# A change to a kernel

A Trainium2 kernel in raw Bass. Each change is traced through the code before it is run; then its result is given, and at the end why.

## The inputs

From the reference program:

~~~python
kernel_name = 'mk_gnn_preln_d4_gnn_r32_98f1df'
~~~

The reference program's inputs, by name, type and shape:

~~~text
x: float32 [50000, 64]
src: int32 [50000]
dst: int32 [50000]
edge_attr_64: float32 [50000, 64]
edge_weight: float32 [50000]
edge_weight1: float32 [50000, 1]
L0_gnn_W_f: float32 [192, 64]
L0_gnn_b_f: float32 [64]
L0_gnn_W_s: float32 [192, 64]
L0_gnn_b_s: float32 [64]
L1_gnn_W1: float32 [129, 64]
L1_gnn_b1: float32 [64]
L1_gnn_W2: float32 [64, 64]
L1_gnn_b2: float32 [64]
L2_gnn_W1l: float32 [64, 320]
L2_gnn_b1l: float32 [320]
L2_gnn_W1r: float32 [64, 320]
L2_gnn_b1r: float32 [320]
L2_gnn_att1: float32 [5, 64]
L2_gnn_bias1: float32 [64]
L2_gnn_W2l: float32 [64, 320]
L2_gnn_b2l: float32 [320]
L2_gnn_W2r: float32 [64, 320]
L2_gnn_b2r: float32 [320]
L2_gnn_att2: float32 [5, 64]
L2_gnn_bias2: float32 [64]
L2_gnn_Wfc: float32 [64, 64]
L2_gnn_bfc: float32 [64]
L3_gnn_W: float32 [64, 64]
L3_gnn_b: float32 [64]
L3_gnn_gamma: float32 [64]
L3_gnn_beta: float32 [64]
~~~

## The kernel

This version passes the check below. Parts that the changes do not touch are left out, as marked.

~~~python
from contextlib import ExitStack
import concourse.bass as bass
from concourse import mybir
F32 = mybir.dt.float32
BF16 = mybir.dt.bfloat16
I32 = mybir.dt.int32
ALU = mybir.AluOpType
ACT = mybir.ActivationFunctionType
AX = mybir.AxisListType
ds = bass.ds
P = 128
N = 50000
E = 50000
C = 64
# ... lines 15 to 19 left out
BLK = 4
PAIRS = TILES // (2 * BLK)
WIN = 2
NB = TILES // BLK
UN = 4
RINGS = 4
LEAD = 6
# ... lines 27 to 33 left out
MOVED = 128
# ... lines 35 to 67 left out
def loop(eng, n, body, peel=1):
# ... lines 69 to 72 left out
def need(eng, sem, count):
    if not (isinstance(count, int) and count <= 0):
        eng.wait_ge(sem, count)
# ... lines 76 to 166 left out
def setup(nc, io, S):
# ... lines 168 to 171 left out
    with Phase(nc) as ctx:
# ... lines 173 to 210 left out
        b0, cut, whole = sb("b0", [3, 2 * C]), sb("cut", [3, 3, 2 * C]), sb("whole", [3, 2 * C])
# ... lines 212 to 281 left out
        with nc.Block() as block:
# ... lines 283 to 475 left out
            def _(pe):
# ... lines 477 to 489 left out
                for c in range(4):
                    for n, row in enumerate((upto, hi, far_upto)):
                        mm = nc.tensor.matmul(turned_col[0:CT, n, c:c + 1], row[0:1, c * CT:(c + 1) * CT], ones[0:1, 0:1], start=True, stop=True)
                mm.then_inc(s_ends, 1)
# ... lines 494 to 496 left out
                for n, left in enumerate((None, wide_diff)):
                    for c in range(4):
                        mm = nc.tensor.matmul(counted[:, n, :], ones[0:CT, :] if left is None else left[:, c, :], passed[:, c, :],
                                              start=(c == 0), stop=(c == 3))
                mm.then_inc(s_ends, 1)
# ... lines 502 to 514 left out
        def sb(name, shape, deep=DEEP):
# ... lines 516 to 651 left out
def node_tables(nc, S):
# ... lines 653 to 655 left out
    with Phase(nc) as ctx:
# ... lines 657 to 659 left out
        def sb(n, shape, deep=DEEP):
            return [ctx.enter_context(nc.sbuf_tensor(f"{n}_{name}_{k}", shape, F32)) for k in range(deep)]
# ... lines 662 to 665 left out
        abp = [ctx.enter_context(nc.psum_tensor(f"abp_{name}_{b}", [P, 2, 4, 2 * C], F32)) for b in range(2)]
# ... lines 667 to 674 left out
        with nc.Block() as block:
# ... lines 676 to 742 left out
            def _(pe):
# ... lines 744 to 751 left out
                def multiply(g):
                    for b, (first, count) in enumerate(PARTS):
                        pe.wait_ge(n_hT, 2 * g + b + 1)
                        need(pe, n_ab, 2 * (g - 1) + b + 1)
                        for j in range(count):
                            for half in range(2):
                                mm = nc.tensor.matmul(abp[b][:, half, j, :], hT[g % TWO][SIDES[half], (first + j) * P:(first + j + 1) * P],
                                                      wab[SIDES[half], :], start=True, stop=True)
                        mm.then_inc(n_prod, 1)
                for g in range(G + 1):
                    if g < G:
                        turn(g)
                    if g >= 1:
                        multiply(g - 1)
# ... lines 766 to 773 left out
def blocks(eng, body, lead=LEAD, unroll=UN):
    for n in range(lead):
        body(n, n, 0)
    with eng.Fori(0, (NB - lead) // unroll) as i:
        for u in range(lead, lead + unroll):
            body(i * unroll + u, u, i)
def has(n, least):
    return not (isinstance(n, int) and n < least)
class NodeSums:
    def __init__(self, nc, S, ctx, name, width, on_act=BLK, picks_on_act=0, deep=RINGS):
        self.nc, self.S, self.width, self.on_act, self.picked_first, self.deep = nc, S, width, on_act, BLK - picks_on_act, deep
# ... lines 785 to 791 stand in the diff
        self.picked_too = ctx.sem(f"picked_too_{name}") if picks_on_act else None
    def hot(self, act, n, u):
        hot = self.hots[u % self.deep]
        need(act, self.summed, BLK * (n - self.deep + 1))
        for t in range(self.on_act):
            ins = self.nc.scalar.activation(hot[:, t, :], self.S["iota_n"][:, 0:P], ACT.Abs, scale=-1.0,
# ... lines 798 to 800 left out
        ours = hot[:, 0:self.on_act, :]
        self.nc.scalar.activation(ours, ours, ACT.Relu, scale=-1.0, bias=1.0).then_inc(self.hot_ready, 1)
    def match(self, dve, n, u):
        count = BLK - self.on_act
        need(dve, self.summed, BLK * (n - self.deep + 1))
        self.nc.vector.tensor_tensor(self.hots[u % self.deep][:, self.on_act:BLK, :], wide(self.S["iota_n"][:, 0:P], 1, count),
                                     wide(self.S["rel"][:, ds(n * BLK + self.on_act, count)], 2, P), ALU.is_equal).then_inc(self.matched, 1)
    def pick(self, dve, n, u, m):
        tiles = slice(0, self.picked_first)
        need(dve, self.summed, BLK * (n - 1))
        self.nc.vector.tensor_tensor(self.split[u % 2][:, tiles, :, :], wide(m[:, tiles, :], 2, WIN),
                                     wide(self.S["part_of"][:, ds(n * BLK, self.picked_first), :], 3, self.width), ALU.mult).then_inc(self.picked, 1)
    def pick_too(self, act, n, u, m):
        need(act, self.summed, BLK * (n - 1))
        for t in range(self.picked_first, BLK):
            for w in range(WIN):
                ins = self.nc.scalar.activation(self.split[u % 2][:, t, w, :], m[:, t, :], ACT.Copy, scale=self.S["part_of"][:, ds(n * BLK + t, 1), w])
        ins.then_inc(self.picked_too, 1)
    def multiply(self, pe, n, u):
# ... lines 820 to 847 stand in the diff
        self.table = table
        def sb(n, shape, count, dt=F32):
            return [ctx.enter_context(nc.sbuf_tensor(f"{n}_{name}_{k}", shape, dt)) for k in range(count)]
        self.near, self.relb, self.hotT = sb("near", [P, BLK, WIN, C], RINGS), sb("relb", [P, BLK * P], RINGS, BF16), sb("hotT", [P, WIN, BLK * P], 2)
        self.left, self.far = sb("left", [P, 1], RING, I32), sb("far", [P, 1], RING)
# ... lines 853 to 859 left out
    def turns(self, eng, body):
        n = eng.value_load(self.S["extra_n"][0:1, 1:2], min_val=1, max_val=EXTRA // RING)
        with eng.Fori(1, n + 1) as i:
# ... lines 863 to 869 left out
        def body(i):
            for k in range(RING):
                pool.wait_ge(self.left_ready[k], 2 * i)
                pool.wait_ge(self.rest_out[k], 16 * i)
                self.nc.gpsimd.tensor_tensor(self.spare[k][:, :], self.S["iota_p"][:, 0:1], self.S["iota_p"][:, 0:1], ALU.add).then_inc(self.asked[k], 1)
                self.nc.gpsimd.indirect_dma_start(out=self.rest[k], out_offset=None, in_=self.table[0:(TILES + 1) * P, :],
                                                  in_offset=bass.IndirectOffsetOnAxis(ap=self.left[k][:, 0:1], axis=0)).then_inc(self.rest_in[k], 16)
        self.turns(pool, body)
    def mask_rest(self, dve):
        def body(i):
            a = self.tiles(dve, i, 0, TILES - 1)
            for k in range(RING):
                self.nc.vector.tensor_copy(self.left[k][:, :], self.S["dst_i"][:, ds(a[k], 1)]).then_inc(self.left_ready[k], 1)
                self.nc.vector.tensor_scalar(self.far[k][:, :], self.S["ahead"][:, ds(a[k], 1)], float(WIN * P), None,
# ... lines 884 to 895 left out
        def body(i):
            a = self.tiles(sp, i, 1, TILES + EXTRA - 1)
            for k in range(RING):
                sp.wait_ge(self.masked[k], i)
                sp.dma_start(self.S["rest_d"][:, ds(a[k], 1), :].rearrange("p a c -> p (a c)"), self.rest[k]).then_inc(self.rest_out[k], 16)
            for k in range(RING):
                sp.wait_ge(self.rest_out[k], 16 * i + 16)
# ... lines 903 to 912 left out
    def load(self, sp, n, u):
# ... lines 914 to 919 left out
        for t in range(BLK):
            sp.dma_start(self.near[k][:, t, :, :], self.table[ds(first[t], WIN * P), :].rearrange("(p w) c -> p w c", w=WIN)).then_inc(self.near_in[k], 16)
# ... lines 922 to 925 left out
    def hot(self, dve, n, u, i):
        dve.wait_ge(self.relb_in[u % RINGS], 16 * (i + u // RINGS + 1))
        need(dve, self.z_used, n - 1)
        for w in range(WIN):
            ins = self.nc.vector.tensor_scalar(self.hotT[u % 2][:, w, :], self.relb[u % RINGS][:, :], self.S["iota_p"][:, w:w + 1], None, ALU.is_equal)
        ins.then_inc(self.hotT_ready, 1)
    def turn(self, pe, n, u, i, zTp, gathered, step=2, between=None):
# ... lines 933 to 936 left out
        for r in range(0, BLK, step):
# ... lines 938 to 941 left out
            for w in range(WIN):
                for t in range(r, r + step):
                    cols = slice(t * P, (t + 1) * P)
                    mm = self.nc.tensor.matmul(zTp[SIDES[1 - t % 2], cols], self.near[k][:, t, w, :], self.hotT[u % 2][:, w, cols], start=False,
                                               stop=(w == WIN - 1), skip_group_check=True)
        mm.then_inc(self.z_used, 1)
class NearTerms:
    def __init__(self, nc, S, ctx, name, source, dest, z, z_used, width):
        self.nc, self.S, self.z, self.z_used = nc, S, z, z_used
        self.source, self.dest = source, dest
        def sb(n, shape, count, dt=F32):
            return [ctx.enter_context(nc.sbuf_tensor(f"{n}_{name}_{k}", shape, dt)) for k in range(count)]
        self.near, self.relb, self.hotT = sb("near", [P, BLK, WIN, width], RINGS), sb("relb", [P, BLK * P], RINGS, BF16), sb("hotT", [P, WIN, BLK * P], 2)
# ... lines 955 to 971 left out
        def body(i):
            for k in range(RING):
                pool.wait_ge(self.left_ready[k], 4 * i)
                pool.wait_ge(self.far_out[k], 16 * i)
                self.nc.gpsimd.tensor_tensor(self.spare[k][:, :], self.S["iota_p"][:, 0:1], self.S["iota_p"][:, 0:1], ALU.add).then_inc(self.asked[k], 1)
                for rows, table, at in ((self.ours, self.source, self.from_i), (self.theirs, self.dest, self.to_i)):
                    self.nc.gpsimd.indirect_dma_start(out=rows[k], out_offset=None, in_=table[:, :],
                                                      in_offset=bass.IndirectOffsetOnAxis(ap=at[k][:, 0:1], axis=0)).then_inc(self.far_in[k], 16)
# ... lines 980 to 1007 left out
        def body(i):
            for k in range(RING):
                sp.wait_ge(self.joined[k], i)
                sp.dma_start(self.source[ds(i * (RING * P) + (TILES + 1 - RING + k) * P, P), :], self.ours[k]).then_inc(self.far_out[k], 16)
            for k in range(RING):
                sp.wait_ge(self.far_out[k], 16 * i + 16)
# ... lines 1014 to 1025 left out
    def load(self, sp, n, u):
# ... lines 1027 to 1032 left out
        for t in range(BLK):
            sp.dma_start(self.near[k][:, t, :, :], self.dest[ds(first[t], WIN * P), :].rearrange("(p w) c -> p w c", w=WIN)).then_inc(self.near_in[k], 16)
    def arrived(self, eng, u, i):
        eng.wait_ge(self.near_in[u % RINGS], 16 * BLK * (i + u // RINGS + 1))
    def hot(self, dve, n, u, i):
        dve.wait_ge(self.relb_in[u % RINGS], 16 * (i + u // RINGS + 1))
        need(dve, self.z_used, n - 1)
        for w in range(WIN):
            ins = self.nc.vector.tensor_scalar(self.hotT[u % 2][:, w, :], self.relb[u % RINGS][:, :], self.S["iota_p"][:, w:w + 1], None, ALU.is_equal)
        ins.then_inc(self.hotT_ready, 1)
def staggered(eng, lag, first, then, between=None):
    for n in range(LEAD):
# ... lines 1045 to 1047 left out
    with eng.Fori(0, (NB - LEAD) // UN) as i:
        for u in range(LEAD, LEAD + UN):
            first(i * UN + u, u)
            then(i * UN + u - lag, u - lag)
# ... lines 1052 to 1055 left out
def gated_edges(nc, io, S):
    h_d, m_rows, ident = S["h_d"], S["m_d"][:, 0:TILES * C].rearrange("p (b c) -> p b c", c=C), S["ident"]
    LAST_E = E - (NB - 1) * BLK * P
    with Phase(nc) as ctx:
# ... lines 1060 to 1062 left out
        def ring(n, shape, count=RINGS):
            return [ctx.enter_context(nc.sbuf_tensor(f"{n}_{name}_{k}", shape, F32)) for k in range(count)]
        def ps(n, shape, count=2):
            return [ctx.enter_context(nc.psum_tensor(f"{n}_{name}_{k}", shape, F32)) for k in range(count)]
# ... lines 1067 to 1070 left out
        sums = NodeSums(nc, S, ctx, name, C, on_act=2, deep=2)
# ... lines 1072 to 1077 left out
        near = NearRows(nc, S, ctx, name, h_d, z, z_used)
        with nc.Block() as block:
            @block.gpsimd
            def _(pool):
                near.fetch_rest(pool)
                near.gather(pool, gathered)
            @block.sync
            def _(sp):
                near.store_rest(sp)
                blocks(sp, lambda n, u, i: near.load(sp, n, u))
            @block.tensor
            def _(pe):
                def turn(n, u, i):
# ... lines 1091 to 1098 left out
                    near.turn(pe, n, u, i, zTp, gathered, BLK, turn_att)
                def project(n, u):
# ... lines 1101 to 1111 left out
                                         skip_group_check=True)
                    for t in range(BLK):
                        rows, q = slice(t % 2 * C, (t % 2 + 1) * C), t // 2
                        mm = nc.tensor.matmul(pre[k][:, t % 2, q, :], aT[k][rows, q * P:(q + 1) * P], S["w0a"][rows, :], start=False, stop=True,
                                              skip_group_check=True)
# ... lines 1117 to 1127 stand in the diff
                def store(n, u):
                    act.wait_ge(m_ready, n + 1)
                    act.dma_start(m_rows[:, ds(n * BLK, BLK), :], m[u % RINGS][:, :, :]).then_inc(m_out[u % RINGS], 16)
                def fetch(n, u):
                    k = u % RINGS
                    need(act, att_used, n - RINGS + 1)
                    if isinstance(n, int) and n == NB - 1:
# ... lines 1135 to 1146 left out
                def gates(n, u):
# ... lines 1148 to 1158 left out
                    act.wait_ge(f_step, 2 * n + 2)
                    for t in range(BLK):
                        nc.scalar.activation(sg[k][:, t, :], ef[k][:, t, :], ACT.Exp, scale=-1.0,
                                             bias=S["gate"][:, ds(n * BLK + t, 1)]).then_inc(sg_ready, 1)
                def body(n, u, i):
# ... lines 1164 to 1174 stand in the diff
                    fetch(n, n)
                for n in range(LEAD):
                    body(n, n, 0)
                with act.Fori(0, (NB - LEAD) // UN - 1) as i:
                    for u in range(LEAD, LEAD + UN):
# ... lines 1180 to 1188 stand in the diff
            @block.vector
            def _(dve):
                for k in range(RINGS):
                    ms = nc.vector.memset(att[k][:, :, :], 0.0)
                ms.then_inc(s_blank, 1)
                near.mask_rest(dve)
                def message(n, u):
                    k = u % 2
                    dve.wait_ge(sg_ready, (BLK + 1) * n + 1)
                    for half in range(2):
                        part = by_half(ln[k])[:, half]
                        nc.vector.scalar_tensor_tensor(out=part, in0=pre[k][:, half, 0:2, C:2 * C], scalar=0.0, in1=part,
                                                       op0=ALU.max, op1=ALU.add).then_inc(soft_ready, 1)
                    dve.wait_ge(sg_ready, (BLK + 1) * (n + 1))
                    dve.wait_ge(soft_ready, 2 * (n + 1))
                def finish_message(n, u, r):
                    need(dve, m_out[u % RINGS], 16 * r)
                    nc.vector.tensor_tensor(m[u % RINGS][:, :, :], ln[u % 2][:, :, :], sg[u % 2][:, :, :], ALU.mult).then_inc(m_ready, 1)
                def pick(n, u):
# ... lines 1208 to 1235 stand in the diff
    with Phase(nc) as ctx:
        name = "e1"
        def sem(n):
            return ctx.sem(f"{n}_{name}")
        def ring(n, shape, count=RINGS, dt=F32):
            return [ctx.enter_context(nc.sbuf_tensor(f"{n}_{name}_{k}", shape, dt)) for k in range(count)]
        def one(n, shape, dt=F32):
            return ring(n, shape, 1, dt)[0]
        def ps(n, shape, count=2):
            return [ctx.enter_context(nc.psum_tensor(f"{n}_{name}_{k}", shape, F32)) for k in range(count)]
# ... lines 1246 to 1248 left out
        sums = NodeSums(nc, S, ctx, name, C)
# ... lines 1250 to 1258 left out
        near = NearTerms(nc, S, ctx, name, h_d, S["g_d"], z, z_used, C)
        with nc.Block() as block:
            @block.gpsimd
            def _(pool):
                nc.gpsimd.iota(iota_hi[:, :], pattern=[[1, TILES]], base=-TILES // 2, channel_multiplier=0,
                               allow_small_or_imprecise_dtypes=True).then_inc(s_iota, 1)
                near.fetch_far(pool)
                near.gather(pool, gathered)
            @block.sync
            def _(sp):
                ew = io["edge_weight1"].rearrange("n a -> a n")
                ew_rows = ew[0, 0:(NB - 1) * BLK * P].rearrange("(n r h e) -> n r h e", r=2, h=2, e=P)
                def load(n, u):
                    k = u % RINGS
                    near.load(sp, n, u)
                    sp.dma_start(aux[k][:, :, :], ew_rows[ds(n, 1)].rearrange("n r h e -> (n h) r e")).then_inc(aux_in[k], 32)
                def load_last(n, u):
                    k, r0 = u % RINGS, n * BLK * P
                    near.load(sp, n, u)
                    sp.dma_start(aux[k][:, 0, :], io["edge_weight1"][r0:r0 + 2 * P, :].rearrange("(h e) a -> h (e a)", h=2)).then_inc(aux_in[k], 16)
                    sp.dma_start(aux[k][0:1, 1, 0:LAST_E - 2 * P], ew[:, r0 + 2 * P:E]).then_inc(aux_in[k], 16)
                near.store_far(sp)
                sp.wait_ge(s_blank, 1)
                for n in range(LEAD):
                    load(n, n)
                with sp.Fori(0, (NB - LEAD) // UN - 1) as i:
                    for u in range(LEAD, LEAD + UN):
                        load(i * UN + u, u)
                for n in range(NB - UN, NB):
                    (load if n < NB - 1 else load_last)(n, n)
            @block.tensor
            def _(pe):
                def turn(n, u, i):
# ... lines 1292 to 1299 left out
                    near.arrived(pe, u, i)
                    pe.wait_ge(near.hotT_ready, n + 1)
                    for q in range(2):
                        for w in range(WIN):
                            for t in (2 * q, 2 * q + 1):
                                mm = nc.tensor.matmul(up[SIDES[t % 2], q * P:(q + 1) * P], near.near[k][:, t, w, :],
                                                      near.hotT[u % 2][:, w, t * P:(t + 1) * P], start=False, stop=(w == WIN - 1), skip_group_check=True)
                    mm.then_inc(z_used, 1)
                def second(n, u):
# ... lines 1309 to 1312 left out
                    for q in range(2):
                        mm = nc.tensor.matmul(to[:, 2 * q:2 * q + 2, :].rearrange("p h c -> p (h c)"), uT[u % 2][:, q * P:(q + 1) * P], S["w1b"][:, :],
                                              start=False, stop=True, skip_group_check=True)
                    mm.then_inc(mp_ready, 1)
                def degrees(n, u):
                    pe.wait_ge(lo_hi, n + 1)
                    for t in range(BLK):
                        mm = nc.tensor.matmul(count[:, :], hot_lo[u % 2][:, t, :], hot_hi[u % 2][:, t, :],
                                              start=(isinstance(n, int) and n == 0 and t == 0), stop=False, skip_group_check=True)
                    mm.then_inc(counted, 1)
                def body(n, u, i):
                    turn(n, u, i)
                    if has(n, 1):
                        second(n - 1, u + 1)
                        degrees(n - 1, u + 1)
                    if has(n, 2):
                        sums.multiply(pe, n - 2, u + UN - 2)
                blocks(pe, body)
                second(NB - 1, NB - 1)
                degrees(NB - 1, NB - 1)
                for n in range(NB - 2, NB):
                    sums.multiply(pe, n, n)
# ... lines 1335 to 1338 left out
            def _(act):
                def store(n, u):
                    act.wait_ge(m_ready, n + 1)
                    act.dma_start(m_rows[:, ds(n * BLK, BLK), :], m[u % RINGS][:, :, :]).then_inc(m_out[u % RINGS], 16)
# ... lines 1343 to 1347 left out
                def body(n, u, i):
                    k = u % 2
                    if has(n, 1):
                        sums.hot(act, n - 1, u + UN - 1)
# ... lines 1352 to 1354 left out
                    if has(n, 1):
                        take(n - 1, u + UN - 1, i + (u - 1) // RINGS)
                    if has(n, 2):
                        store(n - 2, u + 2)
                blocks(act, body)
                sums.hot(act, NB - 1, NB - 1)
                take(NB - 1, NB - 1, (NB - 1) // RINGS)
                for n in range(NB - 2, NB):
                    store(n, n)
# ... lines 1364 to 1366 left out
            def _(dve):
# ... lines 1368 to 1384 left out
                near.join_far(dve)
# ... lines 1386 to 1389 left out
                        nc.vector.tensor_scalar(hot_lo[u % 2][:, t, :], iota_lo[:, :], lof[:, at], None, ALU.is_equal)
                        ins = nc.vector.tensor_scalar(hot_hi[u % 2][:, t, :], iota_hi[:, :], hif[:, at], None, ALU.is_equal)
                    ins.then_inc(lo_hi, 1)
                def message(n, u):
                    dve.wait_ge(m_ready, n + 1)
# ... lines 1395 to 1410 stand in the diff
                nc.vector.tensor_copy(S["deg_out"][:, :], count[:, :])
def copied_edges(nc, S):
    m_rows = S["m_d"][:, 0:TILES * C].rearrange("p (b c) -> p b c", c=C)
    with Phase(nc) as ctx:
        name = "e3"
        z = [ctx.enter_context(nc.sbuf_tensor(f"z_{name}_{k}", [P, BLK, C], F32)) for k in range(RINGS)]
        sums = NodeSums(nc, S, ctx, name, C)
        gathered, stored = ([ctx.sem(f"{n}_{name}_{k}") for k in range(RINGS)] for n in ("gathered", "stored"))
        s_clear = ctx.sem(f"s_clear_{name}")
        with nc.Block() as block:
# ... lines 1421 to 1432 left out
            def _(sp):
                def body(n, u, i):
                    k = u % RINGS
                    sp.wait_ge(gathered[k], 16 * BLK * (i + u // RINGS + 1))
                    sp.dma_start(m_rows[:, ds(n * BLK, BLK), :], z[k][:, :, :]).then_inc(stored[k], 16)
                blocks(sp, body)
# ... lines 1439 to 1441 left out
            def _(pe):
                def body(n, u, i):
                    sums.multiply(pe, n, u)
                blocks(pe, body)
            @block.vector
            def _(dve):
                nc.vector.memset(S["acc"][:, 0:(TILES + 1) * C], 0.0).then_inc(s_clear, 1)
                def pick(n, u, i):
                    dve.wait_ge(gathered[u % RINGS], 16 * BLK * (i + u // RINGS + 1))
                    sums.pick(dve, n, u, z[u % RINGS])
# ... lines 1452 to 1461 stand in the diff
                    sums.hot(act, n, u)
                blocks(act, body)
def extra_pass(nc, S, which):
    width = {2: AW, 3: C + H}.get(which, C)
    m_rows = S["m_d"][:, 0:TILES * width].rearrange("p (b c) -> p b c", c=width)
    sums_to = S["acc_h"][:, :, 0:width] if which in (2, 3) else S["acc3"]
    with Phase(nc) as ctx:
        name = f"r{which}"
        m = [ctx.enter_context(nc.sbuf_tensor(f"m_{name}_{k}", [P, width], F32)) for k in range(RING)]
        at = [ctx.enter_context(nc.sbuf_tensor(f"at_{name}_{k}", [P, 1], F32)) for k in range(RING)]
        hot = [ctx.enter_context(nc.sbuf_tensor(f"hot_{name}_{k}", [P, WIN * P], F32)) for k in range(RING)]
        part = [ctx.enter_context(nc.psum_tensor(f"part_{name}_{k}", [P, WIN, width], F32)) for k in range(RING)]
        m_in, at_ready, hot_ready, summed, added = (
            [ctx.sem(f"{n}_{name}_{k}") for k in range(RING)] for n in ("m_in", "at_ready", "hot_ready", "summed", "added"))
        def all_turns(eng, body):
            n = eng.value_load(S["extra_n"][0:1, 0:1], min_val=1, max_val=EXTRA // RING)
            with eng.Fori(1, n + 1) as i:
# ... lines 1479 to 1483 left out
        with nc.Block() as block:
            @block.sync
            def _(sp):
                for k in range(RING):
                    sp.sem_inc(summed[k], 1)
                def body(i):
                    a = load(sp, 0, i)
                    for k in range(RING):
                        sp.wait_ge(summed[k], i)
                        sp.dma_start(m[k][:, :], m_rows[:, ds(a[k], 1), :].rearrange("p a c -> p (a c)")).then_inc(m_in[k], 16)
                all_turns(sp, body)
            @block.tensor
            def _(pe):
                def body(i):
                    for k in range(RING):
                        pe.wait_ge(hot_ready[k], i)
                        pe.wait_ge(m_in[k], 16 * i)
                        pe.wait_ge(added[k], i)
                        for w in range(WIN):
                            mm = nc.tensor.matmul(part[k][:, w, :], hot[k][:, w * P:(w + 1) * P], m[k][:, :], start=True, stop=True)
                        mm.then_inc(summed[k], 1)
                all_turns(pe, body)
            @block.vector
            def _(dve):
                for k in range(RING):
                    dve.sem_inc(added[k], 1)
                def body(i):
# ... lines 1511 to 1514 left out
                    for k in range(RING):
                        dve.wait_ge(at_ready[k], i)
                        nc.vector.tensor_scalar(hot[k][:, :], S["iota_n"][:, :], at[k][:, 0:1], None, ALU.is_equal).then_inc(hot_ready[k], 1)
                    for k in range(RING):
                        dve.wait_ge(summed[k], i + 1)
                        if k > 0:
                            dve.wait_ge(added[k - 1], i + 1)
                        x = sums_to[:, ds(b[k], WIN), :]
                        nc.vector.tensor_tensor(x, x, part[k][:, :, :], ALU.add).then_inc(added[k], 1)
                    dve.wait_ge(added[RING - 1], i + 1)
                all_turns(dve, body)
class Scan:
    def __init__(self, nc, ctx, acc, g):
        R, W = SP_ROWS, SCAN_W
# ... lines 1529 to 1538 left out
    def load_logits(self, eng, al_d, to, part, side, t0, t1, sem):
        T, W = SCAN_T, SCAN_W
        for h in range(H):
            eng.dma_start(to[h * T + t0:h * T + t1, :],
                          al_d[part * 2 * H + AL_ROWS[side][h], t0 * W:t1 * W].rearrange("(t e) -> t e", e=W)).then_inc(sem, 16)
# ... lines 1544 to 1562 left out
def attention_logits(nc, S, g):
# ... lines 1564 to 1566 left out
    with Phase(nc) as ctx:
# ... lines 1568 to 1570 left out
        def sb(n, shape, count=2):
            return [ctx.enter_context(nc.sbuf_tensor(f"{n}_{name}_{k}", shape, F32)) for k in range(count)]
        z, zT, logit = sb("z", [P, BLK, P], RINGS), sb("zT", [P, BLK * P]), sb("logit", [P, BLK * P])
        leak = sb("leak", [P, NQ, BLK * P])
        zTp = [ctx.enter_context(nc.psum_tensor(f"zTp_{name}_{k}", [P, BLK * P], F32)) for k in range(2)]
        tp = [ctx.enter_context(nc.psum_tensor(f"tp_{name}_{q}", [P, BLK * P], F32)) for q in range(NQ)]
        alp = ctx.enter_context(nc.psum_tensor(f"alp_{name}", [P, BLK * P], F32))
# ... lines 1578 to 1580 left out
        near = NearRows(nc, S, ctx, name, table, z, z_used)
# ... lines 1582 to 1586 left out
        with nc.Block() as block:
# ... lines 1588 to 1592 left out
            def _(sp):
# ... lines 1594 to 1600 left out
                def store(n, u):
                    store_rows(n, u % 2)
# ... lines 1603 to 1617 left out
            def _(pe):
                def contract(n, k):
# ... lines 1620 to 1627 left out
                    for x, left, q, cols in ((0, acat[:, 4, :], 4, HALVES[0]), (1, acat[:, 4, :], 4, HALVES[1]),
                                             (2, acat[:, 3, :], 3, HALVES[0]), (3, alate[:, :], 3, HALVES[1])):
                        mm = nc.tensor.matmul(alp[strip(x), cols], left, leak[k][:, q, cols], start=False, stop=True, skip_group_check=True)
                    mm.then_inc(alp_ready, 1)
# ... lines 1632 to 1634 left out
                def project_whole(n, k):
                    pe.wait_ge(zT_ready, n + 1)
                    for q in range(3):
                        need(pe, leak_ready, (NQ + 2) * (n - 1) + q + 1)
                        for side, left in enumerate((wcat, wswap)):
                            mm = nc.tensor.matmul(by_side(tp[q])[:, side], left[:, q, :], by_side(zT[k])[:, side], start=True, stop=True)
                        mm.then_inc(t_ready, 1)
                def project_halves(n, k):
                    for q in range(2):
                        for side, left in enumerate((wcat, wswap)):
                            rows = SIDES[1 - side]
                            mm = nc.tensor.matmul(tp[3 + side][:, q * 2 * P:(q + 1) * 2 * P].rearrange("p (r e) -> p r e", e=P), left[rows, 3 + q, :],
                                                  by_side(zT[k])[rows, side], start=True, stop=True)
                            if q == 1:
                                mm.then_inc(t_ready, 1)
                def body(n, u, i):
                    turn(n, u, i)
                    if has(n, 1):
                        project_whole(n - 1, (u + 1) % 2)
                    if has(n, 2):
                        contract(n - 2, u % 2)
                    if has(n, 1):
                        project_halves(n - 1, (u + 1) % 2)
# ... lines 1658 to 1705 left out
                def body(n, u, i):
                    near.hot(dve, n, u, i)
                    if has(n, 1):
                        take_rows(n - 1, u - 1, i)
                    if isinstance(n, int):
                        scans.masks(dve, chain, n)
# ... lines 1712 to 1720 left out
def softmax_stats(nc, S, g):
# ... lines 1722 to 1725 left out
    with Phase(nc) as ctx:
# ... lines 1727 to 1741 left out
        with nc.Block() as block:
# ... lines 1743 to 1747 left out
            def _(pe):
                for turn, (held_f, held_b) in enumerate(((ppf, ppb), (pf, pb))):
# ... lines 1750 to 1756 left out
                    for n in range(2):
                        mm = nc.tensor.matmul(pcol[0:R, n:n + 1], row[0:1, n, :], ident[0:1, 0:1], start=True, stop=True)
                    mm.then_inc(s_q, 1)
# ... lines 1760 to 1843 left out
def attention_messages(nc, S, g):
    WIDTH = AW if g == 0 else C + H
    al, als, m_rows = S["al"], S["als"], S["m_d"][:, 0:TILES * WIDTH].rearrange("p (b c) -> p b c", c=WIDTH)
# ... lines 1847 to 1856 left out
    with Phase(nc) as ctx:
        name = f"m{g}"
        def sem(n):
            return ctx.sem(f"{n}_{name}")
        def ring(n, shape, count=RINGS):
            return [ctx.enter_context(nc.sbuf_tensor(f"{n}_{name}_{k}", shape, F32)) for k in range(count)]
# ... lines 1863 to 1869 stand in the diff
        def slot(u, q):
            return 2 if q else u % 2
        with nc.Block() as block:
            @block.sync
            def _(sp):
# ... lines 1875 to 1877 left out
                def store(n, u):
                    sp.wait_ge(m_ready, n + 1)
                    sp.wait_ge(als_in, n + 1)
                    sp.dma_start(m_rows[:, ds(n * BLK, BLK), :], m[u % RINGS][:, :, :]).then_inc(m_out[u % RINGS], 16)
                def body(n, u, i):
                    load(n, u)
                    if has(n, RINGS - 1):
                        store(n - RINGS + 1, u + UN - RINGS + 1)
                blocks(sp, body)
                for n in range(NB - RINGS + 1, NB):
                    store(n, n)
# ... lines 1889 to 1891 left out
            def _(pe):
                def project(n, u):
                    for q in range(2):
                        need(pe, weighted, 2 * n if q else 2 * n - 3)
                        for half in range(2):
                            rows = slice(half * C, (half + 1) * C)
                            mm = nc.tensor.matmul(xl[slot(u, q)][:, half, 0:HC], hs[u % RINGS][rows, q * P:(q + 1) * P], wl[rows, :], start=True, stop=True)
                        mm.then_inc(xl_ready, 1)
                def body(n, u, i):
                    pe.wait_ge(hs_in[u % RINGS], 16 * (i + u // RINGS + 1))
                    project(n, u)
                    if has(n, 2):
                        sums.multiply(pe, n - 2, u + UN - 2)
                blocks(pe, body)
                for n in range(NB - 2, NB):
                    sums.multiply(pe, n, n)
            @block.scalar
            def _(act):
                def pick(n, u):
                    act.wait_ge(m_ready, n + 1)
                    act.wait_ge(als_in, n + 1)
                    sums.pick_too(act, n, u, m[u % RINGS])
                def body(n, u, i):
                    if has(n, 2):
                        pick(n - 2, u + UN - 2)
                    sums.hot(act, n, u)
                    need(act, sums.picked, n - RINGS + 1)
                    need(act, m_out[u % RINGS], 16 * (i + u // RINGS))
                    nc.scalar.copy(m[u % RINGS][:, :, C:C + H], als[:, ds(n * BLK, BLK), :]).then_inc(als_in, 1)
                blocks(act, body)
                for n in range(NB - 2, NB):
                    pick(n, n)
            @block.vector
            def _(dve):
# ... lines 1926 to 1935 left out
                def pick(n, u):
                    dve.wait_ge(m_ready, n + 1)
                    dve.wait_ge(als_in, n + 1)
                    sums.pick(dve, n, u, m[u % RINGS])
                def body(n, u, i):
# ... lines 1941 to 1953 stand in the diff
                    for k in range(RINGS):
                        nc.gpsimd.memset(m[k][:, :, C + H:AW], 1.0)
                begin(nc.gpsimd, slice(HALF, TILES + 1), s_clear)
                def add_heads(n, u, r):
# ... lines 1958 to 1968 left out
                def body(n, u, i):
                    add_heads(n, u, i + u // RINGS)
                blocks(pool, body)
def attention_nodes(nc, S, g):
    UN, RINGS, LEAD = 8, 8, 10
# ... lines 1974 to 1979 left out
    with Phase(nc) as ctx:
# ... lines 1981 to 1985 left out
        def sb(n, shape, count=2):
            return [ctx.enter_context(nc.sbuf_tensor(f"{n}_{name}_{k}", shape, F32)) for k in range(count)]
# ... lines 1988 to 1990 left out
        both = ctx.enter_context(nc.psum_tensor(f"turned_{name}", [P, 2, 2 * P], F32))
        hTp, gTp = both[:, 0], both[:, 1]
        xl = [ctx.enter_context(nc.psum_tensor(f"xl_{name}_{t}", [P, 2, 512], F32)) for t in range(3)]
        fcp = ctx.enter_context(nc.psum_tensor(f"fcp_{name}", [P, BLK, C], F32))
# ... lines 1995 to 2004 left out
        with nc.Block() as block:
            @block.sync
            def _(sp):
                def store(n, u):
                    sp.wait_ge(g_ready, n + 1)
                    sp.dma_start(g_rows[ds(n, 1)].rearrange("g p b c -> (g p) b c"), gout[u % RINGS][:, :, :]).then_inc(g_out[u % RINGS], 16)
                def body(n, u, i):
# ... lines 2012 to 2017 left out
                    elif has(n, RINGS - 1):
                        store(n - RINGS + 1, u + UN - RINGS + 1)
                blocks(sp, body, LEAD, UN)
                if g == 0:
                    for n in range(NB - RINGS + 1, NB):
                        store(n, n)
# ... lines 2024 to 2026 left out
            def _(pe):
# ... lines 2028 to 2035 left out
                def project(n, u):
                    pe.wait_ge(hT_ready, n + 1)
                    for q in range(2):
                        need(pe, weighted, 2 * n if q else 2 * n - 3)
                        for half in range(2):
                            rows = slice(half * C, (half + 1) * C)
                            mm = nc.tensor.matmul(xl[slot(u, q)][:, half, 0:HC], hT[u % 2][rows, q * P:(q + 1) * P], wl[rows, :], start=True, stop=True)
                        mm.then_inc(xl_ready, 1)
# ... lines 2044 to 2049 left out
                def last_layer(n, k):
# ... lines 2051 to 2054 left out
                    for q in range(2):
                        mm = nc.tensor.matmul(fcp[:, 2 * q:2 * q + 2, :].rearrange("p t c -> p (t c)"), gT[k][:, q * P:(q + 1) * P], wfc[:, :],
                                              start=False, stop=True, skip_group_check=True)
                    mm.then_inc(fcp_ready, 1)
                def body(n, u, i):
                    turn(n, u, i)
                    if g == 1 and has(n, 3):
                        turn_back(n - 3, (u + 1) % 2)
                    if has(n, 1):
                        project(n - 1, u + 1)
                    if g == 1 and has(n, 3):
                        last_layer(n - 3, (u + 1) % 2)
# ... lines 2067 to 2091 left out
                def body(n, u, i):
                    take_h(n, u % 2)
                    if g == 1 and has(n, 3):
                        take_g(n - 3, (u + 1) % 2)
                    if g == 0 and has(n, 2):
                        finish_g(n - 2, u + UN - 2, i + (u - 2) // RINGS)
# ... lines 2098 to 2117 left out
                def body(n, u, i):
                    add_rest(n, u % 2)
                    add_halves(n, u % 2)
                    add_total(n, u % 2)
# ... lines 2122 to 2148 left out
                def body(n, u, i):
                    weigh(n, u)
                    if g == 1 and has(n, 2):
                        new_x(n - 2, u + UN - 2, i + (u - 2) // RINGS)
# ... lines 2153 to 2156 left out
def finish(nc, S, out):
    acc, acc3, deg_in, ident, x_d = S["acc"], S["acc3"], S["deg_in"], S["ident"], S["x_d"]
    wide3, bn = S["w3"], S["bn"]
    NB, W = PAIRS, 2 * BLK * C
# ... lines 2161 to 2164 left out
    with Phase(nc) as ctx:
# ... lines 2166 to 2175 left out
        sums, squares = one("sums", [P, NB]), one("squares", [P, NB])
# ... lines 2177 to 2194 left out
        def parts(n):
# ... lines 2196 to 2358 left out
~~~

## The check

Each version is built for the chip and then run in the instruction-level simulator with its race detector on. The run must end, and the outputs must be finite and agree with the reference within bounds. A version can fail by a data race, a semaphore race, a deadlock, NaN or inf, wrong values, a read of memory that it has not written, or a refusal by the build. The simulator fills memory that was never written with NaN and refuses most reads of bytes that still belong to an earlier tile.

## Change 1, to the kernel above

~~~diff
--- before.py
+++ after.py
@@ -785,7 +785,8 @@
         self.sums_to = S["acc3"] if width == C else S["acc_h"][:, :, 0:width]
         self.hots = [ctx.enter_context(nc.sbuf_tensor(f"hot_{name}_{k}", [P, BLK, P], F32)) for k in range(deep)]
         self.split = [ctx.enter_context(nc.sbuf_tensor(f"split_{name}_{k}", [P, BLK, WIN, width], F32)) for k in range(2)]
-        self.parts = [ctx.enter_context(nc.psum_tensor(f"part_{name}_{k}", [P, 2, WIN, MOVED], F32)) for k in range(2)]
+        self.whole = width == C
+        self.parts = [ctx.enter_context(nc.psum_tensor(f"part_{name}_{k}", [P, BLK, WIN, C] if self.whole else [P, 2, WIN, MOVED], F32)) for k in range(2)]
         self.apart, self.hot_ready, self.summed, self.added, self.picked = (
             ctx.sem(f"{n}_{name}") for n in ("apart", "hot_ready", "summed", "added", "picked"))
         self.matched = ctx.sem(f"matched_{name}") if on_act < BLK else None
@@ -820,28 +821,42 @@
         need(pe, self.hot_ready, n + 1)
         pe.wait_ge(self.picked, n + 1)
         for t in range(BLK):
-            if t % 2 == 0:
-                need(pe, self.added, BLK * (n - 1) + t + 2)
+            if self.whole:
+                part = self.parts[u % 2][:, t, :, :]
+                if t == 0:
+                    need(pe, self.added, BLK * (n - 1))
+            else:
+                part = self.parts[t // 2][:, t % 2, :, 0:self.width]
+                if t % 2 == 0:
+                    need(pe, self.added, BLK * (n - 1) + t + 2)
             if t == self.on_act:
                 need(pe, self.matched, n + 1)
             if t == self.picked_first:
                 pe.wait_ge(self.picked_too, n + 1)
-            mm = self.nc.tensor.matmul(self.parts[t // 2][:, t % 2, :, 0:self.width], self.hots[u % self.deep][:, t, :], self.split[u % 2][:, t, :, :],
+            mm = self.nc.tensor.matmul(part, self.hots[u % self.deep][:, t, :], self.split[u % 2][:, t, :, :],
                                        start=True, stop=True)
-            if t % 2:
+            if t % 2 and not self.whole:
                 mm.then_inc(self.summed, 2)
+        if self.whole:
+            mm.then_inc(self.summed, BLK)
     def windows(self, dve, n):
         return self.nc.values_load_multi_w_load_instructions(self.S["lo_i"][0:1, ds(n * BLK, BLK)], engines=(dve.engine,),
                                                              min_val=0, max_val=TILES - 1,
                                                              skip_runtime_bounds_check_because="setup clamps the node of an edge to N - 1 ahead of taking its tile")[1]
-    def add(self, dve, n, los):
+    def add(self, dve, n, u):
+        los = self.windows(dve, n)
         for t in range(BLK):
-            if t % 2 == 0:
-                dve.wait_ge(self.summed, BLK * n + t + 2)
+            if self.whole:
+                part = self.parts[u % 2][:, t, :, :]
+                if t == 0:
+                    dve.wait_ge(self.summed, BLK * (n + 1))
+            else:
+                part = self.parts[t // 2][:, t % 2, :, 0:self.width]
+                if t % 2 == 0:
+                    dve.wait_ge(self.summed, BLK * n + t + 2)
             need(dve, self.added, BLK * n + t)
-            part = self.parts[t // 2]
             x = self.sums_to[:, ds(los[t], WIN), :]
-            self.nc.vector.tensor_tensor(x, x, part[:, t % 2, :, 0:self.width], ALU.add).then_inc(self.added, 1)
+            self.nc.vector.tensor_tensor(x, x, part, ALU.add).then_inc(self.added, 1)
 class NearRows:
     def __init__(self, nc, S, ctx, name, table, z, z_used):
         self.nc, self.S, self.z, self.z_used = nc, S, z, z_used
@@ -1117,11 +1132,13 @@
                     mm.then_inc(pre_ready, 1)
                 def body(n, u, i):
                     turn(n, u, i)
-                    if has(n, 2):
-                        sums.multiply(pe, n - 2, u + UN - 2)
-                    project(n, u)
+                    if has(n, 1):
+                        project(n - 1, u + 1)
+                    if has(n, 3):
+                        sums.multiply(pe, n - 3, u + UN - 3)
                 blocks(pe, body)
-                for n in range(NB - 2, NB):
+                project(NB - 1, 1)
+                for n in range(NB - 3, NB):
                     sums.multiply(pe, n, n)
             @block.scalar
             def _(act):
@@ -1164,11 +1181,11 @@
                     if not (isinstance(n, int) and n + 3 >= NB):
                         fetch(n + 3, u + 3)
                     copies(n, u)
-                    if has(n, 1):
-                        gates(n - 1, u + 1)
-                        sums.hot(act, n - 1, u + UN - 1)
-                    if has(n, 3):
-                        store(n - 3, u + 1)
+                    if has(n, 2):
+                        gates(n - 2, u)
+                        sums.hot(act, n - 2, u + UN - 2)
+                    if has(n, 4):
+                        store(n - 4, u)
                 nc.scalar.preload_act_table_set("natural_log_exp_and_others")
                 act.wait_ge(s_blank, 1)
                 for n in range(3):
@@ -1180,9 +1197,10 @@
                         body(i * UN + u, u, i)
                 for n in range(NB - UN, NB):
                     body(n, n, 0)
-                gates(NB - 1, NB - 1)
-                sums.hot(act, NB - 1, NB - 1)
-                for n in range(NB - 3, NB):
+                for n in range(NB - 2, NB):
+                    gates(n, n)
+                    sums.hot(act, n, n)
+                for n in range(NB - 4, NB):
                     store(n, n)
                 for k in range(RINGS):
                     act.wait_ge(m_out[k], 16 * len(range(k, NB, RINGS)))
@@ -1208,28 +1226,33 @@
                     dve.wait_ge(m_ready, n + 1)
                     sums.pick(dve, n, u, m[u % RINGS])
                 def body(n, u, i):
-                    near.hot(dve, n, u, i)
+                    if has(n, 3):
+                        message(n - 3, u + 1)
+                        finish_message(n - 3, u + UN - 3, i + (u - 3) // RINGS)
+                    if has(n, 2):
+                        sums.match(dve, n - 2, u + UN - 2)
+                    if has(n, 3):
+                        pick(n - 3, u + UN - 3)
+                    if not (isinstance(n, int) and n + 1 >= NB):
+                        near.hot(dve, n + 1, u + 1, i)
                     if has(n, 4):
-                        sums.add(dve, n - 4, sums.windows(dve, n - 4))
-                    if has(n, 2):
-                        message(n - 2, u)
-                        finish_message(n - 2, u + UN - 2, i + (u - 2) // RINGS)
-                    if has(n, 1):
-                        sums.match(dve, n - 1, u + UN - 1)
-                    if has(n, 2):
-                        pick(n - 2, u + UN - 2)
-                blocks(dve, body)
-                sums.add(dve, NB - 4, sums.windows(dve, NB - 4))
-                message(NB - 2, 0)
-                finish_message(NB - 2, NB - 2, (NB - 2) // RINGS)
-                sums.match(dve, NB - 1, NB - 1)
-                pick(NB - 2, NB - 2)
-                sums.add(dve, NB - 3, sums.windows(dve, NB - 3))
-                message(NB - 1, 1)
-                finish_message(NB - 1, NB - 1, (NB - 1) // RINGS)
-                pick(NB - 1, NB - 1)
-                for n in range(NB - 2, NB):
-                    sums.add(dve, n, sums.windows(dve, n))
+                        sums.add(dve, n - 4, u)
+                near.hot(dve, 0, 0, 0)
+                for n in range(LEAD):
+                    body(n, n, 0)
+                with dve.Fori(0, (NB - LEAD) // UN - 1) as i:
+                    for u in range(LEAD, LEAD + UN):
+                        body(i * UN + u, u, i)
+                for n in range(NB - UN, NB):
+                    body(n, n, 0)
+                for n in range(NB - 3, NB):
+                    if n + 1 < NB:
+                        sums.match(dve, n + 1, n + 1)
+                    message(n, n)
+                    finish_message(n, n, n // RINGS)
+                    pick(n, n)
+                    sums.add(dve, n - 1, n - 1)
+                sums.add(dve, NB - 1, NB - 1)
 def plain_edges(nc, io, S):
     h_d, m_rows, ident = S["h_d"], S["m_d"][:, 0:TILES * C].rearrange("p (b c) -> p b c", c=C), S["ident"]
     LAST_E = E - (NB - 1) * BLK * P
@@ -1395,16 +1418,15 @@
                     sums.pick(dve, n, u, m[u % RINGS])
                 def body(n, u, i):
                     near.hot(dve, n, u, i)
-                    los = sums.windows(dve, n - 3) if has(n, 3) else None
                     digits(n, u)
                     if has(n, 3):
-                        sums.add(dve, n - 3, los)
+                        sums.add(dve, n - 3, u + 1)
                     if has(n, 1):
                         message(n - 1, u + UN - 1)
                 blocks(dve, body)
                 message(NB - 1, NB - 1)
                 for n in range(NB - 3, NB):
-                    sums.add(dve, n, sums.windows(dve, n))
+                    sums.add(dve, n, n)
                 dve.wait_ge(counted, NB)
                 nc.vector.memset(hot_lo[0][:, 0, :], 0.0).then_inc(s_zero, 1)
                 dve.wait_ge(counted, NB + 1)
@@ -1452,10 +1474,10 @@
                 def body(n, u, i):
                     pick(n, u, i)
                     if has(n, 1):
-                        sums.add(dve, n - 1, sums.windows(dve, n - 1))
+                        sums.add(dve, n - 1, u + 1)
                 dve.wait_ge(s_clear, 1)
                 blocks(dve, body)
-                sums.add(dve, NB - 1, sums.windows(dve, NB - 1))
+                sums.add(dve, NB - 1, NB - 1)
             @block.scalar
             def _(act):
                 def body(n, u, i):
@@ -1863,7 +1885,7 @@
         hs, m = ring("hs", [P, 2 * P]), ring("m", [P, BLK, WIDTH])
         prod, half_sum = ring("prod", [P, BLK, HC], 2), ring("half_sum", [P, BLK, 2, C], 2)
         xl = [ctx.enter_context(nc.psum_tensor(f"xl_{name}_{t}", [P, 2, 512], F32)) for t in range(3)]
-        sums = NodeSums(nc, S, ctx, name, WIDTH, picks_on_act=1)
+        sums = NodeSums(nc, S, ctx, name, WIDTH, picks_on_act=2)
         hs_in, m_out = ([sem(f"{n}_{k}_") for k in range(RINGS)] for n in ("hs_in", "m_out"))
         xl_ready, weighted, step, als_in, m_ready, s_clear = (
             sem(n) for n in ("xl_ready", "weighted", "step", "als_in", "m_ready", "s_clear"))
@@ -1941,13 +1963,12 @@
                     if has(n, 2):
                         pick(n - 2, u + UN - 2)
                     weigh(n, u)
-                    if has(n, 3):
-                        sums.add(dve, n - 3, sums.windows(dve, n - 3))
+                    if has(n, 2):
+                        sums.add(dve, n - 2, u)
                 blocks(dve, body)
                 for n in range(NB - 2, NB):
                     pick(n, n)
-                    sums.add(dve, n - 1, sums.windows(dve, n - 1))
-                sums.add(dve, NB - 1, sums.windows(dve, NB - 1))
+                    sums.add(dve, n, n)
             @block.gpsimd
             def _(pool):
                 if g == 0:
~~~

### Trace

1. The diff, in order.
 - `NodeSums.__init__`: adds `whole = width == C`; `parts[k]` becomes `[P, BLK, WIN, C]` in that case.
 - `multiply`: the whole case writes `parts[u % 2][:, t]`, waits on `added` once and adds `BLK` to `summed` once.
 - `add`: takes `u`, loads the windows inside and, in the whole case, waits on `summed` once.
 - Gated PE: `turn(n)`, `project(n-1, u+1)`, `multiply(n-3)`, with new tails.
 - Gated ACT: gates and hot lag by 2, store by 4.
 - Gated DVE: new order, `near.hot` one block ahead, an explicit loop and tail.
 - `plain_edges` and `copied_edges`: the new `add` argument.
 - `attention_messages`: `picks_on_act=2`, `add` at lag 2, new tail.

2. Shape of `parts`. Whole: 4*2*64*4 = 2048 bytes. Old: 2*2*128*4 = 2048 bytes. Each is one bank, so PSUM does not grow. Tile t covers fp32 columns 128t to 128t+127. Each matmul has `start=True`. The Trainium skill (PSUM) states that this clears has-written bits over the bank, not data, and nothing here accumulates. Tiles 0 to 2 survive the later starts.

3. Can PE write a bank that DVE still reads? `multiply(n)` writes `parts[n%2]` after `added >= BLK*(n-1)`. Each `add` increments four times, so that value means adds 0 to n-2 are complete, and n-2 was the last user of the bank. For n=2 the wait is 4, and for n=97 it is 384. DVE reads block n only after `summed >= 4*(n+1)`, posted by the last matmul; the TensorE page says matmuls complete in program order. Block n+1 goes to the other bank. No conflict in the whole case.

4. Do other users of `summed` survive the coarser increment? `hot` and `match` wait for `BLK*(n-deep+1)`, and `pick` for `BLK*(n-1)`. All are multiples of 4, and `summed` still reaches 4*98. In the other branch the code keeps increments of 2 and `parts[t // 2]`.

5. Parity of the new `u` arguments. NB is twice PAIRS, so even; with 50000 rows in tiles of 128 rounded up to eights it is 98. Gated: `multiply(n-3, u+1)` and `add(n-4, u)` agree in parity. Plain: `add(n-3, u+1)` agrees with `multiply(n-2, u+2)`. Copied: `add(n-1, u+1)` agrees with `multiply(n, u)`. Tails pass n itself. `project(n-1, u+1)` is right modulo 2 only; `pre` has `count=2` and `pre[k]` and `aT[k]` share k, so modulo 2 is the consistent use. `project(NB - 1, 1)` is block 97, odd.

6. Gated `near.hot(n+1, u+1, i)`. It waits on `relb_in[(u+1)%4]` for `16*(i+(u+1)//4+1)`. At u=9, n+1=4i+10, the slot is 2 and its use number is i+3, which matches. `z_used >= n` means turn n-1 has finished with `hotT[(n+1)%2]`. Block 0 is made before the loop. The loop has 23-1=22 trips, n=6 to 93; then 94 to 97, and 97 skips block 98. Each block is made once.

7. Gated rings. `finish_message(n-3, u+1, i+(u-3)//4)` uses `m[(n-3)%4]` and waits for its earlier stores: n=7 gives slot 0, r=1, 16. `store(n-4, u)` has the same slot modulo 4. The ACT tail stores 94 to 97 after body 97 stored 93. `finish_message(97)` needs the store of 93, already issued. Hots are two deep: `match(n-2)` and ACT `hot(n-2)` need `summed >= 4*(n-3)`, the end of multiply n-4.

8. Does the gated order close a cycle?
 - DVE body n: message n-3 needs gates n-3 (ACT body n-1) and project n-3 (PE body n-2). Match n-2 needs multiply n-4 (PE body n-1). `near.hot(n+1)` needs turn n-1. Add n-4 needs multiply n-4.
 - PE body n-1: turn n-1 needs hotT n-1 (DVE body n-2). Project n-2 needs copies of n-2 and release of `pre` by message n-4 (DVE body n-1, first item). Multiply n-4 needs pick n-4 (DVE body n-1), match n-4 and hot n-4 (bodies n-2), and adds through n-6 (DVE body n-2).
 - ACT body n: gates n-2 needs project n-2; hot n-2 needs multiply n-4; both are in PE body n-1.
 Every edge leads backwards.

9. Gated tail. DVE starts with match 96, needing multiply 94, which is in PE body 97. Message 95 uses gates 95 from ACT body 97; it releases project 97. Pick 95 releases multiply 95, which releases match 97 and hot 97. Adds run 94, 95, 96, 97 after body 97 added 93. Nothing is skipped or doubled.

10. Is `pre` protected now that project n-1 precedes multiply n-3? Formerly the picked wait of multiply n-2 also implied message n-2 was over ahead of project n. Now multiply n-4 is the latest before project n-1, while message n-3 must have read `pre`. The head of `project` is left out; a wait of its own on `soft_ready` or the like would serve, and the printed lines do not show it. `soft_ready` exists and is keyed by block. This stays the weakest point. For `aT`, turn n still follows project n-2 in PE order, so an order carried by turn survives.

11. Plain and copied. Plain PE body n-1 finishes multiply n-3 ahead of DVE's add n-3 in body n, using picks made by body n-2. Copied: multiply n needs add n-2, from DVE body n-1, and pick n needs multiply n-2. Tails cover 95 to 97 and 97. Loading windows inside `add` only moves the register load.

12. Attention. `picked_first` is 2, so DVE writes split tiles 0 and 1, and ACT tiles 2 and 3. PE waits on `picked_too` at t=2, before the first ACT tile. DVE `add(n-2)` follows weigh n; PE runs project n and then multiply n-2, whose pick comes first in both bodies n, and its `added` waits reach only block n-3, from DVE body n-1. The tail does pick and add 96, then 97. Later writers of `m` wait in lines left out, but ACT already read each block under the same counter, once per block.

13. Forecast: the counts, banks and tails agree and no cycle appears. The riskiest access is project n-1 writing `pre` before multiply n-3; its release by message n-3 rests on the unprinted head. The new `parts[u % 2]` write is closed by `need(pe, self.added, BLK * (n - 1))`. A pass is expected.

Verdict before the run: it passes the check (chance of passing: 80 in 100).

### Result

The version passed the check.

## Why change 1 passed

A near version deadlocked:

~~~text
DeadlockException: Deadlock detected!
simulate(): machine quiescent with 43 timeline(s) still parked — deadlock:
  core 0 I-3689: parked on SemWait { wait: SyncWait { sync_type: semaphore, id: 127, ant_name: Some("soft_ready_e0"), wait_mode: sem_ge_imm, wait_value: Some(192), wait_reg: None }, receive_overhead_ns: 29 }
  core 0 I-4316: parked on SemWait { wait: SyncWait { sync_type: semaphore, id: 122, ant_name: Some("pre_ready_e0"), wait_mode: sem_ge_imm, wait_value: Some(98), wait_reg: None }, receive_overhead_ns: 4 }
[cut]
~~~

From that version to this one:

~~~diff
--- before.py
+++ after.py
@@ -1246,7 +1246,7 @@
                 for n in range(NB - UN, NB):
                     body(n, n, 0)
-                sums.match(dve, NB - 2, NB - 2)
-                sums.match(dve, NB - 1, NB - 1)
                 for n in range(NB - 3, NB):
+                    if n + 1 < NB:
+                        sums.match(dve, n + 1, n + 1)
                     message(n, n)
                     finish_message(n, n, n // RINGS)
~~~

The easiest place to break was the DVE tail of the gated phase. There `match` waits on a multiply that itself needs a later `pick`. Its line `need(dve, self.summed, BLK * (n - self.deep + 1))` with `deep=2` makes match 97 wait for 4*96 = 384, the end of multiply 95. That multiply runs `pe.wait_ge(self.picked, n + 1)`, so it needs pick 95.

The passing code issues `sums.match(dve, n + 1, n + 1)` inside the tail loop. Match 97 therefore comes in the trip for 96, after message 95 and pick 95. Match 96 waits for 380, multiply 94, whose pick was made in body 97.

The near version issued both matches before the loop, so DVE stood at match 97 with pick 95 still behind it. Its message fits. A wait for `soft_ready_e0` at 192 = 2*96 needs message 95; the waiter is likely PE's `project(NB - 1, 1)`, since DVE had not reached its own such wait. The wait for `pre_ready_e0` at 98 is likely ACT's gates of block 97. The `summed` wait itself is not among the printed lines.

The rule comes from the code: a wait must not precede, on its own in-order queue, the instruction that leads to its increment.

On a chip. No chip run of this version is shown, and a pass in the simulator leaves that open.

The trace in hindsight. Step 9 decided it: "Pick 95 releases multiply 95, which releases match 97 and hot 97" is exactly the order the near version lacked. One remark too wide, in step 12: "Later writers of `m` wait in lines left out". The ACT copy into `m` has its waits printed, `need(act, sums.picked, n - RINGS + 1)` and the one on `m_out`.

Step 10's doubt about `pre` rested on the left-out head of `project`. The wait at 192 likely is that head, 2*(97-1), asking for message 95, and the pass with the race detector agrees for the simulator. Steps 5 (TILES, k) and 8 (heads of `turn` and `copies`) also rested partly on left-out lines.

To carry over. When a pipelined loop's lags change, trace the hand-written tail on each queue: for every wait on a ring's release, check that the pick or message leading to that release, if the same engine issues it, is issued earlier.
